# First full version of the raw-Bass two-layer kernel: sparse gated MLP with per-row magnitude cut, post-norm, gated FFN, post-norm

A Trainium2 kernel in raw Bass, reviewed for correctness before it was run.

## The reference

~~~python
import numpy as np
import jax
import jax.numpy as jnp
def _softmax(x, axis=-1):
    return jax.nn.softmax(x, axis=axis)
def _gelu(x):
    return jax.nn.gelu(x, approximate=True)
def _silu(x):
    return jax.nn.silu(x)
def _sigmoid(x):
    return jax.nn.sigmoid(x)
def _layernorm(x, axis=-1, eps=1e-05):
    m = jnp.mean(x, axis=axis, keepdims=True)
    v = jnp.var(x, axis=axis, keepdims=True)
    return (x - m) / jnp.sqrt(v + eps)
def _scatter_add(tgt, idx, src, axis=0):
    return tgt.at[idx].add(src)
def _segment_sum(src, seg, n):
    return jax.ops.segment_sum(src, seg, n)
kernel_name = 'mk_seq_postln_d1_jaxref_r8_1ee367'
def setup_inputs(seed: int=0):
    np.random.seed(seed)
    _w = jnp.asarray
    def _L0_attn_setup():
        import jax, jax.numpy as jnp
        import numpy as np
        K_FACTOR = 0.5
        key = jax.random.key(seed)
        k1, k2, k3, k4 = jax.random.split(key, 4)
        B, S, H, I = (1, 256, 512, 1376)
        x = jax.random.normal(k1, (B, S, H), dtype=jnp.float32)
        w_gate = jax.random.normal(k2, (I, H), dtype=jnp.float32) * 0.02
        w_up = jax.random.normal(k3, (I, H), dtype=jnp.float32) * 0.02
        w_down = jax.random.normal(k4, (H, I), dtype=jnp.float32) * 0.02
        return {'x': x, 'w_gate': w_gate, 'w_up': w_up, 'w_down': w_down}
    _L0_attn_in = _L0_attn_setup()
    def _L0_ffn_setup():
        import jax, jax.numpy as jnp
        import numpy as np
        HD, M = (512, 1792)
        key = jax.random.key(seed)
        k_x, k_g, k_u, k_d = jax.random.split(key, 4)
        scale = 1.0 / np.sqrt(HD)
        x = jax.random.normal(k_x, (4, 256, HD), dtype=jnp.float16)
        W_gate = jax.random.normal(k_g, (M, HD), dtype=jnp.float16) * jnp.float16(scale)
        W_up = jax.random.normal(k_u, (M, HD), dtype=jnp.float16) * jnp.float16(scale)
        W_down = jax.random.normal(k_d, (HD, M), dtype=jnp.float16) * jnp.float16(1.0 / np.sqrt(M))
        return {'x': x, 'W_gate': W_gate, 'W_up': W_up, 'W_down': W_down}
    _L0_ffn_in = _L0_ffn_setup()
    _d = {'L0_attn_x': _L0_attn_in['x'], 'L0_attn_w_gate': _L0_attn_in['w_gate'], 'L0_attn_w_up': _L0_attn_in['w_up'], 'L0_attn_w_down': _L0_attn_in['w_down'], 'L0_ffn_W_gate': _L0_ffn_in['W_gate'], 'L0_ffn_W_up': _L0_ffn_in['W_up'], 'L0_ffn_W_down': _L0_ffn_in['W_down']}
    _x0 = _d['L0_attn_x']
    _d['L0_attn_x'] = jax.random.normal(jax.random.fold_in(jax.random.key(seed), 1), (4, 256, 512), dtype=_x0.dtype)
    del _x0
    return _d
def reference(L0_attn_x, L0_attn_w_gate, L0_attn_w_up, L0_attn_w_down, L0_ffn_W_gate, L0_ffn_W_up, L0_ffn_W_down):
    def _L0_attn_ref(x, w_gate, w_up, w_down):
        import jax, jax.numpy as jnp
        import numpy as np
        K_FACTOR = 0.5
        s = jax.nn.silu(jnp.einsum('bsh,ih->bsi', x, w_gate))
        B, S, I = s.shape
        k = int(K_FACTOR * I)
        _, idx = jax.lax.top_k(-jnp.abs(s), k)
        flat = s.reshape(B * S, I)
        rows = jnp.arange(B * S)[:, None]
        flat = flat.at[rows, idx.reshape(B * S, k)].set(0.0)
        s = flat.reshape(B, S, I)
        s = s * jnp.einsum('bsh,ih->bsi', x, w_up)
        return jnp.einsum('bsi,hi->bsh', s, w_down)
    def _L0_ffn_ref(x, W_gate, W_up, W_down):
        import jax, jax.numpy as jnp
        import numpy as np
        HD, M = (512, 1792)
        gate = jnp.einsum('bsh,mh->bsm', x, W_gate)
        up = jnp.einsum('bsh,mh->bsm', x, W_up)
        h = jax.nn.silu(gate) * up
        out = jnp.einsum('bsm,hm->bsh', h, W_down)
        return out
    x = L0_attn_x
    x = _layernorm(x + _L0_attn_ref(x, L0_attn_w_gate, L0_attn_w_up, L0_attn_w_down), axis=-1)
    x = _layernorm(x + _L0_ffn_ref(x, L0_ffn_W_gate, L0_ffn_W_up, L0_ffn_W_down), axis=-1)
    return x
_drawn_inputs = setup_inputs
def setup_inputs(seed=0):
    import zlib
    import numpy as np
    out = dict(_drawn_inputs(seed))
    spreads = {}
    factors = {}
    for name, (base, spread) in spreads.items():
        noise = np.random.default_rng([zlib.crc32(name.encode()), seed]).standard_normal(out[name].shape)
        drawn = base * np.exp(spread * noise) if base else spread * noise
        out[name] = jnp.asarray(drawn.astype(out[name].dtype))
    for name, factor in factors.items():
        out[name] = (out[name] * factor).astype(out[name].dtype)
    return out
~~~

## The kernel

A first version; none has passed the check yet.

The kernel runs both layers on one core with hand-written semaphores. It splits fp32 operands into float32r high and low parts, so three fast matmuls stand in for one exact product. The cut that zeroes the 688 smallest |silu| values per row is found by four sign-count passes plus a top-16 lookup, with a bitwise search as fallback for any tile that misses. Layer one is pipelined over eight token tiles and layer two over fourteen hidden blocks per half, with layer-two weights and buffers placed over dead layer-one storage.

~~~python
import concourse.bass as bass
from concourse import mybir
from contextlib import ExitStack
def build(nc, x, w_gate, w_up, w_down, v_gate, v_up, v_down, out):
    f32, f32r = mybir.dt.float32, mybir.dt.float32r
    f16, i32, i8 = mybir.dt.float16, mybir.dt.int32, mybir.dt.int8
    ALU, ACT = mybir.AluOpType, mybir.ActivationFunctionType
    P = 128
    HD = x.shape[2]
    TOK = x.shape[0] * x.shape[1]
    NT = TOK // P
    KB = HD // P
    I = w_gate.shape[0]
    IB = -(-I // P)
    IW = [min(P, I - P * b) for b in range(IB)]
    CH = [(c, min(c + 512, I)) for c in range(0, I, 512)]
    NC_ = len(CH)
    GRP = [list(range(4 * g, min(4 * g + 4, IB))) for g in range(NC_)]
    ZERO = I // 2
    M2 = v_gate.shape[0]
    MB = M2 // P
    HALF = TOK // 2
    TH = HALF // P
    UP = 1024.0
    EPS = 1e-5
    START, SLOPE, AIM, NEAR = 0.782, 655.0, ZERO + 8, 7.5
    PASSES = 4
    xf = x.rearrange("b s h -> (b s) h")
    of = out.rearrange("b s h -> (b s) h")
    x2_dram = nc.dram_tensor("x2_scratch", [TOK, HD], f32).ap()
    ctx = ExitStack()
    with ctx:
        base = -(-nc.sbuf_base // 64) * 64
        at = [base]
        def place(name, shape, dt, size, offset=None):
            if offset is None:
                offset = at[0]
                at[0] += -(-size // 32) * 32
            return nc.alloc_sbuf_tensor_at(name, [P] + shape, dt, offset=offset), offset
        wg_hi, A0 = place("wg_hi", [KB, I], f32r, KB * I * 4)
        wg_lo, _ = place("wg_lo", [KB, I], f32r, KB * I * 4)
        wu_hi, B0 = place("wu_hi", [KB, I], f32r, KB * I * 4)
        wu_lo, _ = place("wu_lo", [KB, I], f32r, KB * I * 4)
        wd_hi, C0 = place("wd_hi", [IB, HD], f32r, IB * HD * 4)
        wd_lo, _ = place("wd_lo", [IB, HD], f32r, IB * HD * 4)
        x16, X0 = place("x16", [NT * 2 * HD], f16, NT * 2 * HD * 2)
        nat = [place("nat0", [2048], f32, 0, X0)[0], place("nat1", [2048], f32, 0, X0 + 8192)[0]]
        x_in = [place(f"x_in{i}", [HD], f32, HD * 4)[0] for i in range(2)]
        x_res, _ = place("x_res", [HD], f32, HD * 4)
        x2, _ = place("x2", [HD], f32, HD * 4)
        xt_hi = [place(f"xt_hi{i}", [KB, P], f32r, HD * 4)[0] for i in range(2)]
        xt_lo = [place(f"xt_lo{i}", [KB, P], f32r, HD * 4)[0] for i in range(2)]
        s0, S0 = place("s0", [I], f32, I * 4)
        s1, _ = place("s1", [I], f32, I * 4)
        a0, _ = place("a0", [I], f32, I * 4)
        a1, _ = place("a1", [I], f32, I * 4)
        s_buf, a_buf = [s0, s1], [a0, a1]
        h_buf, _ = place("h_buf", [I], f32, I * 4)
        ht_hi = [place(f"ht_hi{i}", [4, P], f32r, 2048)[0] for i in range(2)]
        ht_lo = [place(f"ht_lo{i}", [4, P], f32r, 2048)[0] for i in range(2)]
        signs, _ = place("signs", [I], i8, I)
        ident, _ = place("ident", [P], f32, P * 4)
        ident16, _ = place("ident16", [P], f16, P * 2)
        rank, _ = place("rank", [17], f32, 17 * 4)
        top, _ = place("top", [16], f32, 64)
        small, _ = place("small", [64], f32, 256)
        ints, _ = place("ints", [8], i32, 32)
        nat.append(place("nat2", [2048], f32, 8192)[0])
        assert at[0] <= nc.sbuf_usable_end, (at[0], nc.sbuf_usable_end)
        ng, _ = place("ng", [MB, HD], f16, 0, A0)
        nu, _ = place("nu", [MB, HD], f16, 0, A0 + MB * HD * 2)
        nd, _ = place("nd", [KB, M2], f16, 0, A0 + 2 * MB * HD * 2)
        vgu, _ = place("vgu", [2 * KB, M2], f16, 0, B0)
        res = [place(f"res{j}", [HD], f32, 0, B0 + 2 * KB * M2 * 2 + j * HD * 4)[0] for j in range(TH)]
        vd, _ = place("vd", [MB, HD], f32r, 0, C0)
        C1 = C0 + MB * HD * 4
        h2_hi = [place(f"h2_hi{i}", [HALF], f32r, 0, C1 + i * 2048)[0] for i in range(2)]
        h2_lo = [place(f"h2_lo{i}", [HALF], f32r, 0, C1 + 4096 + i * 2048)[0] for i in range(2)]
        sg = [place(f"sg{i}", [HALF], f32, 0, C1 + 8192 + i * 2048)[0] for i in range(2)]
        h2 = [place(f"h2{i}", [HALF], f32, 0, C1 + 12288 + i * 2048)[0] for i in range(2)]
        x2t, _ = place("x2t", [2, KB, TOK], f16, 0, S0)
        cols = iter(range(64))
        def col(n=1):
            c = [next(cols) for _ in range(n)]
            return small[:, c[0]:c[-1] + 1]
        half_c, one_c, good, keep, below, cnt, jj, jok = (col() for _ in range(8))
        abs_sum, sign_sum, err, far, step, neg_t, unit, unit2 = (col() for _ in range(8))
        start_c, unit_c, unit2_c, aim_c, minus_c = (col() for _ in range(5))
        pos_t = [col(), col()]
        stats, mv, rstd, var_e = col(6), col(2), col(), col()
        stats2, mv2, rstd2, var_e2 = col(6), [col(2) for _ in range(TH)], col(TH), col(TH)
        tie_m, le = col(), col()
        bit, found, tried, gain, n_good = (ints[:, i:i + 1] for i in range(5))
        def bank(name):
            return ctx.enter_context(nc.psum_tensor(name, [P, 512], f32))
        gu = [bank(f"gu{i}") for i in range(3)]
        tp = [bank(f"tp{i}") for i in range(3)]
        dn = bank("dn")
        xb = bank("xb")
        g2, u2, t2gu, t2d = gu[0], gu[1], gu[2], xb
        acc = [tp[0], tp[1], tp[2], dn]
        sem = {}
        def S(name):
            if name not in sem:
                sem[name] = ctx.enter_context(nc.semaphore(name))
            return sem[name]
        CR = {"u_mul": 3, "h_done": 3, "sel_done": 1, "y_done": 1, "ht_lo": 3, "d_mm": 2, "x2_saved": 16}
        def done(name, n):
            return n + CR.get(name, 0)
        STEPS = NT - 2
        def steps(eng, step_fn):
            with eng.Fori(0, STEPS - 1, 2) as i:
                step_fn(i, 0)
                step_fn(i + 1, 1)
            step_fn(STEPS, 0)
            step_fn(STEPS + 1, 1)
        def steps2(eng, fn, between=lambda: None, after=lambda half: None):
            for q in range(2):
                fn(q, q % 2, True)
            with eng.Fori(2, MB - 3, 2) as i:
                fn(i, 0, True)
                fn(i + 1, 1, True)
            fn(MB - 2, 0, False)
            between()
            fn(MB - 1, 1, False)
            after(0)
            for q in range(2):
                fn(MB + q, q, False)
            with eng.Fori(MB + 2, 2 * MB - 3, 2) as i:
                fn(i, 0, False)
                fn(i + 1, 1, False)
            fn(2 * MB - 2, 0, False)
            fn(2 * MB - 1, 1, False)
            after(1)
        def is_last(t, k):
            return isinstance(t, int) and t >= NT - k
        def nat_rows(src, b):
            return src[P * b:P * b + IW[b], :]
        NSLAB = 10
        def slab_view(n):
            return nat[n % 3]
        def prologue_groups():
            for w in range(2):
                for b in range(IB):
                    yield ("gu", w, b)
            for hb in range(KB):
                for g in range(NC_):
                    yield ("d", hb, g)
        GROUPS = list(prologue_groups())
        N_WG, N_WU, N_ALL = IB, 2 * IB, len(GROUPS)
        def slab_of(g):
            return 3 * g[1] + g[2] // 4 if g[0] == "gu" else 6 + g[1]
        last_group_of_slab = {slab_of(g): n for n, g in enumerate(GROUPS)}
        def group_dst(g):
            n = GROUPS.index(g)
            if g[0] == "gu":
                hi, lo = ((wg_hi, wg_lo), (wu_hi, wu_lo))[g[1]]
                b = g[2]
                c = slice(P * b, P * b + IW[b])
                src = tp[n % 3][:, :].rearrange("p (k c) -> p k c", k=KB)[:, :, 0:IW[b]]
                return hi[:, :, c], lo[:, :, c], src
            bl = GRP[g[2]]
            c = slice(P * g[1], P * g[1] + P)
            src = tp[n % 3][:, 0:P * len(bl)].rearrange("p (k c) -> p k c", c=P)
            return wd_hi[:, bl[0]:bl[-1] + 1, c], wd_lo[:, bl[0]:bl[-1] + 1, c], src
        vg_v = v_gate.rearrange("(m p) h -> p m h", p=P)
        vu_v = v_up.rearrange("(m p) h -> p m h", p=P)
        vd_v = v_down.rearrange("(b p) m -> p b m", p=P)
        NG_SPLIT = [0, 2, 7, MB]
        block = ctx.enter_context(nc.Block())
        @block.sync
        def _(eng):
            eng.nop().then_inc(S("x2_saved"), 16)
            for t in range(2):
                if t:
                    eng.wait_ge(S("x_loaded"), 16 * t)
                eng.dma_start(x_in[t][:, :], xf[P * t:P * t + P, :]).then_inc(S("x_loaded"), 16)
            for n in range(NSLAB):
                if n >= 3:
                    eng.wait_ge(S("w_tr"), last_group_of_slab[n - 3] + 1)
                dst, s = slab_view(n), S(f"slab{n}")
                if n < 6:
                    src = (w_gate, w_up)[n // 3]
                    bl = GRP[n % 3]
                    full = [b for b in bl if IW[b] == P]
                    eng.dma_start(dst[:, 0:HD * len(full)].rearrange("p (b h) -> p b h", h=HD),
                                  src[P * full[0]:P * full[-1] + P, :].rearrange("(b p) h -> p b h", p=P)
                                  ).then_inc(s, 16)
                    for b in bl[len(full):]:
                        o = HD * (b - bl[0])
                        eng.dma_start(dst[0:IW[b], o:o + HD], nat_rows(src, b)).then_inc(s, 16)
                else:
                    hb = n - 6
                    eng.dma_start(dst[:, 0:I], w_down[P * hb:P * hb + P, :]).then_inc(s, 16)
            def body(t, more):
                if more:
                    eng.wait_ge(S("x_tr"), t + 1)
                    eng.wait_ge(S("x_loaded"), 16 * t + 32)
                    dst = x_in_all(t)
                    eng.dma_start(dst, xf[bass.ds(t * P + 2 * P, P), :]).then_inc(S("x_loaded"), 16)
                eng.wait_ge(S("y_done"), t + 1)
                eng.dma_start(x_res[:, :], xf[bass.ds(t * P, P), :]).then_inc(S("xr_loaded"), 16)
                eng.wait_ge(S("x2_done"), t + 1)
                eng.dma_start(x2_dram[bass.ds(t * P, P), :], x2[:, :]).then_inc(S("x2_saved"), 16)
            def x_in_all(t):
                return x_in[par[0]][:, :]
            par = [0]
            with eng.Fori(0, STEPS - 1, 2) as i:
                for k in range(2):
                    par[0] = k
                    body(i + k, True)
            body(NT - 2, False)
            eng.wait_ge(S("g_mm"), 3 * NT)
            for n, (lo, hi) in enumerate(zip(NG_SPLIT, NG_SPLIT[1:])):
                eng.dma_start(ng[:, lo:hi, :], vg_v[:, lo:hi, :]).then_inc(S(f"n2_{n}"), 16)
                eng.dma_start(nu[:, lo:hi, :], vu_v[:, lo:hi, :]).then_inc(S(f"n2_{n}"), 16)
                if n == 0:
                    eng.dma_start(nd[:, :, :], vd_v).then_inc(S("nd"), 16)
            body(NT - 1, False)
            eng.wait_ge(S("x2_saved"), 16 * (NT + 1))
            eng.wait_ge(S("u_mm"), 3 * NT)
            for j in range(TH):
                eng.dma_start(res[j][:, :], x2_dram[P * j:P * j + P, :]).then_inc(S("res"), 16)
            for half in range(2):
                for j in range(TH):
                    t = TH * half + j
                    eng.wait_ge(S("o_done"), t + 1)
                    eng.dma_start(of[P * t:P * t + P, :], res[j][:, :]).then_inc(S("out"), 16)
                if half == 0:
                    eng.wait_ge(S("out"), 16 * TH)
                    for j in range(TH):
                        t = TH + j
                        eng.dma_start(res[j][:, :], x2_dram[P * t:P * t + P, :]).then_inc(S("res"), 16)
            eng.wait_ge(S("out"), 16 * NT)
        @block.gpsimd
        def _(eng):
            eng.memset(ident[:, :], 0.0)
            eng.memset(ident16[:, :], 0.0)
            eng.memset(half_c, -0.5)
            eng.memset(one_c, 1.0)
            eng.memset(minus_c, -1.0)
            eng.memset(start_c, -START / I)
            eng.memset(unit_c, -0.5 * START / I / SLOPE)
            eng.memset(unit2_c, -0.5 * 0.85 * START / I / SLOPE)
            eng.memset(aim_c, float(I - 2 * AIM))
            for k in range(17):
                eng.memset(rank[:, k:k + 1], float(k - 1))
            eng.drain()
            for m in (ident, ident16):
                eng.affine_select(out=m[:, :], in_=m[:, :], compare_op=ALU.not_equal, fill=1.0,
                                  base=0, pattern=[[-1, P]], channel_multiplier=1)
            eng.drain()
            eng.nop().then_inc(S("consts"), 1)
            def search(t, p):
                eng.wait_ge(S("abs_done"), t + 1)
                eng.tensor_tensor(unit, abs_sum, unit_c, ALU.mult)
                eng.tensor_tensor(unit2, abs_sum, unit2_c, ALU.mult)
                eng.tensor_tensor(neg_t, abs_sum, start_c, ALU.mult).then_inc(S("thr"), 1)
                eng.drain()
                for n in range(PASSES):
                    eng.wait_ge(S("counted"), t * PASSES + n + 1)
                    eng.tensor_tensor(err, sign_sum, aim_c, ALU.subtract)
                    eng.drain()
                    eng.tensor_scalar(far, err, err, 4 * NEAR * NEAR, ALU.mult, ALU.is_gt)
                    eng.tensor_scalar(step, err, unit if n < 2 else unit2, None, ALU.mult)
                    eng.drain()
                    last = n == PASSES - 1
                    ins = eng.tensor_scalar(neg_t, step, far, neg_t, ALU.mult, ALU.add)
                    if last:
                        eng.drain()
                        if p is not None:
                            eng.wait_ge(S("sel_done"), t)
                        ins = eng.tensor_tensor(pos_t[parity[0]], neg_t, minus_c, ALU.mult)
                    ins.then_inc(S("thr"), 1)
                    eng.drain()
            parity = [0]
            search(0, None)
            def step_fn(t, p):
                if not is_last(t, 1):
                    parity[0] = 1 - p
                    search(t + 1, p)
                eng.wait_ge(S("var_done"), t + 1)
                eng.tensor_tensor(rstd, var_e, half_c, ALU.pow).then_inc(S("rstd"), 1)
            steps(eng, step_fn)
            for t in range(NT):
                eng.wait_ge(S("var2_done"), t + 1)
                j = t % TH
                eng.tensor_tensor(rstd2[:, j:j + 1], var_e2[:, j:j + 1], half_c, ALU.pow).then_inc(S("rstd2"), 1)
        @block.scalar
        def _(eng):
            def x_hi(t, p):
                eng.wait_ge(S("x_tr"), t + 1)
                eng.activation(xt_hi[p][:, :, :], xb[:, :].rearrange("p (k c) -> p k c", k=KB),
                               ACT.Copy).then_inc(S("xt_hi"), 1)
            def weights_hi(n):
                hi, _, src = group_dst(GROUPS[n])
                eng.wait_ge(S("w_tr"), n + 1)
                eng.activation(hi, src, ACT.Copy).then_inc(S("w_hi"), 1)
            def silu(t, p, c):
                lo, hi = CH[c]
                eng.wait_ge(S("g_mm"), 3 * t + c + 1)
                eng.activation(s_buf[p][:, lo:hi], gu[c][:, 0:hi - lo], ACT.Silu).then_inc(S("g_act"), 1)
            def absolute(t, p):
                eng.wait_ge(S("g_act"), 3 * t + 3)
                eng.activation(a_buf[p][:, :], s_buf[p][:, :], ACT.Abs,
                               accum_out=abs_sum).then_inc(S("abs_done"), 1)
            def count(t, p, n):
                eng.wait_ge(S("thr"), t * (PASSES + 1) + n + 1)
                eng.wait_ge(S("abs_done"), t + 1)
                eng.activation(signs[:, :], a_buf[p][:, :], ACT.Sign, bias=neg_t,
                               accum_out=sign_sum).then_inc(S("counted"), 1)
            def h_hi(t, g, b):
                eng.wait_ge(S("ht_tr"), 3 * t + g + 1)
                eng.wait_ge(S("d_mm"), 3 * t + g + 1)
                w = P * len(GRP[g])
                eng.activation(ht_hi[b][:, 0:len(GRP[g]), :],
                               tp[g][:, 0:w].rearrange("p (k c) -> p k c", c=P),
                               ACT.Copy).then_inc(S("ht_hi"), 1)
            x_hi(0, 0)
            x_hi(1, 1)
            for n in range(N_WG):
                weights_hi(n)
            for c in range(NC_):
                silu(0, 0, c)
            absolute(0, 0)
            for n in range(N_WG, N_ALL):
                k = n - N_WG
                if k % 3 == 0 and k // 3 < PASSES:
                    count(0, 0, k // 3)
                weights_hi(n)
            def step_fn(t, p):
                q = 1 - p
                if not is_last(t, 1):
                    eng.wait_ge(S("h_done"), 3 * t + 3)
                    for c in range(NC_):
                        silu(t + 1, q, c)
                    absolute(t + 1, q)
                    count(t + 1, q, 0)
                    count(t + 1, q, 1)
                if not is_last(t, 2):
                    eng.wait_ge(S("u_mm"), 3 * t + 3)
                    x_hi(t + 2, p)
                h_hi(t, 0, p)
                h_hi(t, 1, q)
                if not is_last(t, 1):
                    count(t + 1, q, 2)
                h_hi(t, 2, p)
                if not is_last(t, 1):
                    count(t + 1, q, 3)
            steps(eng, step_fn)
            def x2t_copy(t):
                eng.wait_ge(S("x2t_tr"), t + 1)
                src = t2gu[:, :].bitcast(f16).rearrange("p (j c) -> p j c", c=P)
                eng.activation(x2t[:, :, :, P * t:P * t + P].rearrange("p a k c -> p (a k) c"), src,
                               ACT.Copy).then_inc(S("x2t_ev"), 1)
            def vgu_copy(m):
                eng.wait_ge(S("vgu_tr"), m + 1)
                src = t2gu[:, :].bitcast(f16).rearrange("p (j c) -> p j c", c=P)
                eng.activation(vgu[:, :, bass.ds(m * P, P)], src, ACT.Copy).then_inc(S("vgu_ev"), 1)
            def gate2(q, p):
                eng.wait_ge(S("g2_mm"), q + 1)
                if not (isinstance(q, int) and q < 2):
                    eng.wait_ge(S("h2_done"), q - 1)
                eng.activation(sg[p][:, :], g2[:, :], ACT.Silu, scale=1.0 / UP).then_inc(S("sg_done"), 1)
            def h2_high(q, p):
                eng.wait_ge(S("h2_done"), q + 1)
                if not (isinstance(q, int) and q < 2):
                    eng.wait_ge(S("dn_mm"), 4 * q - 4)
                eng.activation(h2_hi[p][:, :], h2[p][:, :], ACT.Copy).then_inc(S("h2_hi"), 1)
            eng.wait_ge(S("h_done"), done("h_done", 3 * NT))
            for t in range(TH):
                x2t_copy(t)
            vgu_copy(0)
            vgu_copy(1)
            eng.wait_ge(S("d_mm"), done("d_mm", 3 * NT))
            def step2(q, p, more):
                gate2(q, p)
                if more:
                    vgu_copy(q + 2)
                h2_high(q, p)
            steps2(eng, step2, lambda: [x2t_copy(t) for t in range(TH, NT)])
        @block.vector
        def _(eng):
            v = nc.vector
            for name, n in CR.items():
                if name in ("u_mul", "h_done", "sel_done", "y_done", "ht_lo"):
                    eng.nop().then_inc(S(name), n)
            def x_low(t, p):
                eng.wait_ge(S("xt_hi"), t + 1)
                v.tensor_tensor(xt_lo[p][:, :, :], xb[:, :].rearrange("p (k c) -> p k c", k=KB),
                                xt_hi[p][:, :, :], ALU.subtract).then_inc(S("xt_lo"), 1)
            def weights_lo(n):
                hi, lo, src = group_dst(GROUPS[n])
                eng.wait_ge(S("w_hi"), n + 1)
                v.tensor_tensor(lo, src, hi, ALU.subtract).then_inc(S("w_lo"), 1)
            def select(t, p):
                a = a_buf[p]
                eng.wait_ge(S("thr"), t * (PASSES + 1) + PASSES + 1)
                eng.wait_ge(S("abs_done"), t + 1)
                v.tensor_scalar(h_buf[:, :], a[:, :], pos_t[p], None, ALU.is_lt, ALU.add, accum_out=cnt)
                eng.drain()
                v.scalar_tensor_tensor(h_buf[:, :], a[:, :], pos_t[p], a[:, :], ALU.is_lt, ALU.mult)
                eng.drain()
                v.tensor_scalar(jj, cnt, float(ZERO + 1), None, ALU.subtract)
                v.max(top[:, 0:8], h_buf[:, :])
                eng.drain()
                v.tensor_scalar(jok, jj, 14.5, None, ALU.is_le)
                v.match_replace(h_buf[:, :], top[:, 0:8], h_buf[:, :], -1.0)
                eng.drain()
                v.max(top[:, 8:16], h_buf[:, :])
                eng.drain()
                v.scalar_tensor_tensor(h_buf[:, 0:16], rank[:, 1:17], jj, top[:, :], ALU.is_equal,
                                       ALU.mult, accum_out=keep)
                v.scalar_tensor_tensor(h_buf[:, 16:32], rank[:, 0:16], jj, top[:, :], ALU.is_equal,
                                       ALU.mult, accum_out=below)
                eng.drain()
                v.tensor_scalar(good, keep, below, jok, ALU.is_gt, ALU.mult).then_inc(S("sel_done"), 1)
            def up_times_s(t, p, c):
                lo, hi = CH[c]
                eng.wait_ge(S("u_mm"), 3 * t + c + 1)
                eng.wait_ge(S("abs_done"), t + 1)
                v.tensor_tensor(s_buf[p][:, lo:hi], gu[c][:, 0:hi - lo], s_buf[p][:, lo:hi],
                                ALU.mult).then_inc(S("u_mul"), 1)
            def settle(t, p):
                a, found_f = a_buf[p], found.bitcast(f32)
                eng.wait_ge(S("flag_mm"), t + 1)
                v.tensor_copy(n_good[0:1, :], xb[0:1, 0:1]).then_inc(S("flag_read"), 1)
                eng.drain()
                n = eng.value_load(n_good[0:1, :], min_val=0, max_val=P)
                with eng.If(n != P):
                    v.memset(bit.bitcast(f32), 2.0)
                    v.memset(found, 0)
                    eng.drain()
                    with eng.Fori(0, 31):
                        v.tensor_tensor(tried, found, bit, ALU.bitwise_or)
                        eng.drain()
                        v.tensor_scalar(h_buf[:, :], a[:, :], tried.bitcast(f32), None, ALU.is_lt,
                                        ALU.add, accum_out=cnt)
                        eng.drain()
                        v.tensor_scalar(le, cnt, ZERO - 0.5, None, ALU.is_le)
                        eng.drain()
                        v.tensor_scalar(gain, bit, le, None, ALU.mult)
                        eng.drain()
                        v.tensor_tensor(found, found, gain, ALU.bitwise_or)
                        v.tensor_scalar(bit, bit, 1, None, ALU.logical_shift_right)
                        eng.drain()
                    v.tensor_scalar(h_buf[:, :], a[:, :], found_f, None, ALU.is_lt, ALU.add, accum_out=cnt)
                    eng.drain()
                    v.tensor_scalar(tie_m, cnt, -1.0, float(ZERO), ALU.mult, ALU.add)
                    v.tensor_scalar(h_buf[:, :], a[:, :], found_f, None, ALU.is_equal)
                    eng.drain()
                    v.tensor_tensor_scan(h_buf[:, :], h_buf[:, :], h_buf[:, :], 0.0, ALU.add, ALU.max)
                    eng.drain()
                    v.tensor_scalar(h_buf[:, :], h_buf[:, :], tie_m, None, ALU.is_le)
                    eng.drain()
                    v.scalar_tensor_tensor(h_buf[:, :], a[:, :], found_f, h_buf[:, :], ALU.is_equal, ALU.mult)
                    eng.drain()
                    v.scalar_tensor_tensor(a[:, :], h_buf[:, :], -3e38, a[:, :], ALU.mult, ALU.add)
                    v.tensor_copy(keep, found_f)
                    eng.drain()
                with eng.Else():
                    eng.nop()
            def hidden(t, p, c):
                lo, hi = CH[c]
                v.scalar_tensor_tensor(h_buf[:, lo:hi], a_buf[p][:, lo:hi], keep, s_buf[p][:, lo:hi],
                                       ALU.is_ge, ALU.mult).then_inc(S("h_done"), 1)
            def h_low(t, g, b):
                eng.wait_ge(S("ht_hi"), 3 * t + g + 1)
                w, n = P * len(GRP[g]), len(GRP[g])
                v.tensor_tensor(ht_lo[b][:, 0:n, :], tp[g][:, 0:w].rearrange("p (k c) -> p k c", c=P),
                                ht_hi[b][:, 0:n, :], ALU.subtract).then_inc(S("ht_lo"), 1)
            def norm(t):
                eng.wait_ge(S("d_mm"), done("d_mm", 3 * t + 3))
                eng.wait_ge(S("xr_loaded"), 16 * t + 16)
                eng.wait_ge(S("x2_saved"), 16 * t + 16)
                v.tensor_tensor(x2[:, :], dn[:, :], x_res[:, :], ALU.add).then_inc(S("y_done"), 1)
                eng.drain()
                v.bn_stats(stats, x2[:, :])
                eng.drain()
                v.bn_aggr(mv, stats)
                eng.drain()
                v.tensor_scalar(var_e, mv[:, 1:2], EPS, None, ALU.add).then_inc(S("var_done"), 1)
                eng.wait_ge(S("rstd"), t + 1)
                v.tensor_scalar(x2[:, :], x2[:, :], mv[:, 0:1], rstd, ALU.subtract, ALU.mult
                                ).then_inc(S("x2_done"), 1)
                eng.drain()
                hi = x16[:, bass.ds(t * 2 * HD, HD)]
                lo = x16[:, bass.ds(t * 2 * HD + HD, HD)]
                v.tensor_scalar(hi, x2[:, :], UP, None, ALU.mult)
                eng.drain()
                v.scalar_tensor_tensor(lo, x2[:, :], UP, hi, ALU.mult, ALU.subtract).then_inc(S("x16"), 1)
            x_low(0, 0)
            x_low(1, 1)
            for n in range(N_WU):
                weights_lo(n)
            eng.wait_ge(S("consts"), 1)
            select(0, 0)
            for n in range(N_WU, N_ALL):
                weights_lo(n)
            def step_fn(t, p):
                q = 1 - p
                up_times_s(t, p, 0)
                up_times_s(t, p, 1)
                settle(t, p)
                eng.drain()
                hidden(t, p, 0)
                hidden(t, p, 1)
                up_times_s(t, p, 2)
                eng.drain()
                hidden(t, p, 2)
                if not is_last(t, 2):
                    x_low(t + 2, p)
                h_low(t, 0, p)
                h_low(t, 1, q)
                h_low(t, 2, p)
                if not is_last(t, 1):
                    select(t + 1, q)
                norm(t)
            steps(eng, step_fn)
            def vd_copy(m):
                eng.wait_ge(S("vd_tr"), m + 1)
                v.tensor_copy(vd[:, bass.ds(m, 1), :].rearrange("p a c -> p (a c)"),
                              t2d[:, 0:HD // 2].bitcast(f16)).then_inc(S("vd_ev"), 1)
            def h2_mul(q, p):
                eng.wait_ge(S("sg_done"), q + 1)
                eng.wait_ge(S("u2_mm"), q + 1)
                if not (isinstance(q, int) and q < 2):
                    eng.wait_ge(S("h2_hi"), q - 1)
                v.scalar_tensor_tensor(h2[p][:, :], u2[:, :], 1.0 / UP, sg[p][:, :], ALU.mult,
                                       ALU.mult).then_inc(S("h2_done"), 1)
            def h2_low(q, p):
                eng.wait_ge(S("h2_hi"), q + 1)
                v.tensor_tensor(h2_lo[p][:, :], h2[p][:, :], h2_hi[p][:, :],
                                ALU.subtract).then_inc(S("h2_lo"), 1)
            in_half = [0]
            def step2(q, p, more):
                if in_half[0] == 0:
                    vd_copy(q)
                h2_mul(q, p)
                h2_low(q, p)
            def finish(half):
                in_half[0] = 1
                for j in range(TH):
                    t = TH * half + j
                    eng.wait_ge(S("dn_mm"), 4 * MB * (half + 1) - TH + j + 1)
                    if j == 0:
                        eng.wait_ge(S("res"), 16 * TH * (half + 1))
                    v.tensor_tensor(res[j][:, :], acc[j][:, :], res[j][:, :], ALU.add).then_inc(S("y2_done"), 1)
                    eng.drain()
                    v.bn_stats(stats2, res[j][:, :])
                    eng.drain()
                    v.bn_aggr(mv2[j], stats2)
                    eng.drain()
                    v.tensor_scalar(var_e2[:, j:j + 1], mv2[j][:, 1:2], EPS, None, ALU.add
                                    ).then_inc(S("var2_done"), 1)
                for j in range(TH):
                    t = TH * half + j
                    eng.wait_ge(S("rstd2"), t + 1)
                    v.tensor_scalar(res[j][:, :], res[j][:, :], mv2[j][:, 0:1], rstd2[:, j:j + 1],
                                    ALU.subtract, ALU.mult).then_inc(S("o_done"), 1)
            steps2(eng, step2, after=finish)
        @block.tensor
        def _(eng):
            eng.nop().then_inc(S("d_mm"), CR["d_mm"])
            def x_transpose(t, p):
                eng.wait_ge(S("x_loaded"), 16 * t + 16)
                if isinstance(t, int) and t < 2:
                    if t:
                        eng.wait_ge(S("xt_lo"), t)
                else:
                    eng.wait_ge(S("flag_read"), t - 1)
                for k in range(KB):
                    ins = eng.transpose(xb[:, P * k:P * k + P], x_in[p][:, P * k:P * k + P], ident[:, :])
                ins.then_inc(S("x_tr"), 1)
            def weights_transpose(n):
                g = GROUPS[n]
                s = slab_of(g)
                src, bk = slab_view(s), tp[n % 3]
                eng.wait_ge(S(f"slab{s}"), 32 if s < 6 and s % 3 == 2 else 16)
                if n >= 3:
                    eng.wait_ge(S("w_lo"), n - 2)
                if g[0] == "gu":
                    b = g[2]
                    o, w = HD * (b % 4), IW[b]
                    for k in range(KB):
                        ins = eng.transpose(bk[:, P * k:P * k + w], src[0:w, o + P * k:o + P * k + P],
                                            ident[0:w, 0:w])
                else:
                    for k, b in enumerate(GRP[g[2]]):
                        ins = eng.transpose(bk[0:IW[b], P * k:P * k + P], src[:, P * b:P * b + IW[b]],
                                            ident[:, :])
                ins.then_inc(S("w_tr"), 1)
            def project(p, hi, lo, c):
                a, b = CH[c]
                n = 3 * KB
                i = 0
                for k in range(KB):
                    for xt, w in ((xt_hi[p], hi), (xt_hi[p], lo), (xt_lo[p], hi)):
                        ins = eng.matmul(gu[c][:, 0:b - a], xt[:, k, :], w[:, k, a:b],
                                         start=(i == 0), stop=(i == n - 1))
                        i += 1
                return ins
            def gate(t, p):
                eng.wait_ge(S("xt_lo"), t + 1)
                for c in range(NC_):
                    if isinstance(t, int) and t == 0:
                        eng.wait_ge(S("w_lo"), GRP[c][-1] + 1)
                    else:
                        eng.wait_ge(S("u_mul"), 3 * t + c - 2)
                    project(p, wg_hi, wg_lo, c).then_inc(S("g_mm"), 1)
            def up(t, p, c):
                if not is_last(t, 1):
                    eng.wait_ge(S("g_act"), 3 * t + 3 + c + 1)
                else:
                    eng.wait_ge(S("u_mul"), done("u_mul", 3 * t - 3 + c + 1))
                project(p, wu_hi, wu_lo, c).then_inc(S("u_mm"), 1)
            def h_transpose(t, g):
                eng.wait_ge(S("h_done"), done("h_done", 3 * t + g + 1))
                eng.wait_ge(S("ht_lo"), 3 * t + g + 1)
                for k, b in enumerate(GRP[g]):
                    ins = eng.transpose(tp[g][0:IW[b], P * k:P * k + P], h_buf[:, P * b:P * b + IW[b]],
                                        ident[:, :])
                ins.then_inc(S("ht_tr"), 1)
            def down(t, g, b_):
                eng.wait_ge(S("ht_lo"), done("ht_lo", 3 * t + g + 1))
                if g == 0:
                    eng.wait_ge(S("y_done"), t + 1)
                for k, b in enumerate(GRP[g]):
                    w = IW[b]
                    hi, lo = ht_hi[b_][0:w, k, :], ht_lo[b_][0:w, k, :]
                    eng.matmul(dn[:, :], hi, wd_hi[0:w, b, :], start=(b == 0), stop=False)
                    eng.matmul(dn[:, :], hi, wd_lo[0:w, b, :], start=False, stop=False)
                    ins = eng.matmul(dn[:, :], lo, wd_hi[0:w, b, :], start=False, stop=(b == IB - 1))
                ins.then_inc(S("d_mm"), 1)
            eng.wait_ge(S("consts"), 1)
            x_transpose(0, 0)
            x_transpose(1, 1)
            for n in range(N_WG):
                weights_transpose(n)
            gate(0, 0)
            for n in range(N_WG, N_ALL):
                weights_transpose(n)
            eng.wait_ge(S("w_lo"), N_ALL)
            def step_fn(t, p):
                q = 1 - p
                if not is_last(t, 1):
                    gate(t + 1, q)
                up(t, p, 0)
                eng.wait_ge(S("sel_done"), done("sel_done", t + 1))
                eng.matmul(xb[0:1, 0:1], good, one_c, start=True, stop=True).then_inc(S("flag_mm"), 1)
                up(t, p, 1)
                up(t, p, 2)
                if not is_last(t, 2):
                    x_transpose(t + 2, p)
                h_transpose(t, 0)
                h_transpose(t, 1)
                down(t, 0, p)
                h_transpose(t, 2)
                down(t, 1, q)
                down(t, 2, p)
            steps(eng, step_fn)
            def x2t_transpose(t):
                eng.wait_ge(S("x16"), t + 1)
                if 0 < t:
                    eng.wait_ge(S("x2t_ev"), t)
                if t == TH:
                    eng.wait_ge(S("vgu_ev"), MB)
                bk = t2gu[:, :].bitcast(f16)
                for j in range(2 * KB):
                    ins = eng.transpose(bk[:, P * j:P * j + P],
                                        x16[:, t * 2 * HD + P * j:t * 2 * HD + P * j + P], ident16[:, :])
                ins.then_inc(S("x2t_tr"), 1)
            def vgu_transpose(m):
                if isinstance(m, int) and m == 0:
                    eng.wait_ge(S("x2t_ev"), TH)
                else:
                    eng.wait_ge(S("vgu_ev"), m)
                bk = t2gu[:, :].bitcast(f16)
                for w, src in enumerate((ng, nu)):
                    for k in range(KB):
                        o = (w * KB + k) * P
                        ins = eng.transpose(bk[:, o:o + P],
                                            src[:, bass.ds(m, 1), P * k:P * k + P].rearrange("p a c -> p (a c)"),
                                            ident16[:, :])
                ins.then_inc(S("vgu_tr"), 1)
            def vd_transpose(m):
                if not (isinstance(m, int) and m == 0):
                    eng.wait_ge(S("vd_ev"), m)
                bk = t2d[:, :].bitcast(f16)
                for hb in range(KB):
                    ins = eng.transpose(bk[:, P * hb:P * hb + P], nd[:, hb, bass.ds(m * P, P)], ident16[:, :])
                ins.then_inc(S("vd_tr"), 1)
            def gate_up2(q, m, half):
                tok = slice(half * HALF, half * HALF + HALF)
                for w, bk in enumerate((g2, u2)):
                    if not (isinstance(q, int) and q == 0):
                        eng.wait_ge(S(("sg_done", "h2_done")[w]), q)
                    for k in range(KB):
                        for part in range(2):
                            ins = eng.matmul(bk[:, :], vgu[:, w * KB + k, bass.ds(m * P, P)],
                                             x2t[:, part, k, tok], start=(k + part == 0),
                                             stop=(k == KB - 1 and part == 1))
                    ins.then_inc(S(("g2_mm", "u2_mm")[w]), 1)
            def down2(q, m, p, first, last):
                eng.wait_ge(S("h2_lo"), q + 1)
                for j in range(TH):
                    if first and q:
                        eng.wait_ge(S("y2_done"), j + 1)
                    c = slice(P * j, P * j + P)
                    rhs = vd[:, bass.ds(m, 1), :].rearrange("p a c -> p (a c)")
                    eng.matmul(acc[j][:, :], h2_hi[p][:, c], rhs, start=first, stop=False)
                    eng.matmul(acc[j][:, :], h2_lo[p][:, c], rhs, start=False, stop=last
                               ).then_inc(S("dn_mm"), 1)
            for t in range(TH):
                x2t_transpose(t)
            loads = {0: 0, NG_SPLIT[1]: 1, NG_SPLIT[2]: 2}
            eng.wait_ge(S("n2_0"), 32)
            vgu_transpose(0)
            vgu_transpose(1)
            eng.wait_ge(S("vgu_ev"), 1)
            gate_up2(0, 0, 0)
            eng.wait_ge(S("nd"), 16)
            eng.wait_ge(S("n2_1"), 32)
            eng.wait_ge(S("y_done"), done("y_done", NT))
            def step2(q, p, more):
                first_half = in_half[0] == 0
                m = q if first_half else q - MB
                if more:
                    vgu_transpose(q + 2)
                if first_half:
                    vd_transpose(q)
                if not (isinstance(q, int) and q == 2 * MB - 1):
                    if isinstance(q, int) and q == MB - 1:
                        eng.wait_ge(S("x2t_ev"), NT)
                        gate_up2(q + 1, 0, 1)
                        in_half[0] = 1
                    else:
                        if first_half:
                            eng.wait_ge(S("vgu_ev"), q + 2)
                        gate_up2(q + 1, m + 1, 0 if first_half else 1)
                if first_half:
                    eng.wait_ge(S("vd_ev"), q + 1)
                down2(q, m, p, isinstance(q, int) and q in (0, MB),
                      isinstance(q, int) and q in (MB - 1, 2 * MB - 1))
                if isinstance(q, int) and q == 1:
                    eng.wait_ge(S("n2_2"), 32)
            in_half = [0]
            steps2(eng, step2, between=lambda: [x2t_transpose(t) for t in range(TH, NT)])
_INS = ['L0_attn_x', 'L0_attn_w_gate', 'L0_attn_w_up', 'L0_attn_w_down',
        'L0_ffn_W_gate', 'L0_ffn_W_up', 'L0_ffn_W_down']
_OUTS = [((4, 256, 512), 'float32')]
def kernel(**inputs):
    import numpy as _np
    import concourse.bacc as _bacc
    from concourse import mybir as _mybir
    from concourse.bass_utils import run_bass_kernel_spmd as _run
    nc = _bacc.Bacc("TRN2", target_bir_lowering=False, num_devices=1)
    arrays, args = {}, []
    for name in _INS:
        a = _np.ascontiguousarray(inputs[name])
        arrays[f"in_{name}_dram"] = a
        args.append(nc.dram_tensor(f"in_{name}_dram", a.shape, _mybir.dt.from_np(a.dtype), kind="ExternalInput").ap())
    for i, (shape, dtype) in enumerate(_OUTS):
        dt = _mybir.dt.from_np(_np.dtype(dtype))
        args.append(nc.dram_tensor(f"out_{i}_dram", shape, dt, kind="ExternalOutput").ap())
    build(nc, *args)
    r = _run(nc, [arrays], core_ids=[0])
    return r.results[0]["out_0_dram"]
~~~

## The check

The check is the build for the chip, then a run in the instruction-level simulator with its race detector on. The run must end, and the outputs must be finite and agree with the reference within bounds. The ways it can end:

A. it passes
B. a data race: two accesses to the same memory (SBUF, PSUM or DRAM) that nothing orders, a PSUM bank conflict among them
C. a semaphore race: a wait that different increments can meet, or an increment or clear that is not ordered with a wait and can change what the wait sees
D. deadlock or hang: instructions wait on each other for ever, whether the build finds the cycle, the simulator stops, or the run times out
E. NaN or inf turns up in an output or on the way
F. wrong values: finite, but they differ from the reference by more than the check allows
G. a read of memory that was never written or still holds another tile's data, or an access out of bounds
H. the build refuses the kernel: no space, an operand or instruction that the hardware rules do not allow, or a check of the builder such as low-precision accumulation
I. the chip stops the program with an error

## The review, before the run

**Space.** Placed buffers total 212,384 bytes per partition. The Trainium skill's SBUF page puts usable space at about 208 KiB (212,992), which leaves 608 bytes for `nc.sbuf_base`. This is tight but should fit. The overlays fit too:
- `ng`/`nu`/`nd` take 43,008 of 44,032.
- `vgu` plus `res` take 36,864 of 44,032.
- `vd` plus the h2 buffers take exactly 45,056.
- `x2t` takes 16,384 and stops before `a1`.

`small` uses 57 of 64 columns, and all eight PSUM banks are used.

**Overlay ordering.**
- `x16` over `nat0`/`nat1`: vector reaches `norm(0)` only after every `weights_lo`, hence after every transpose.
- `ng` loads wait `g_mm` 24, and `res` loads wait `u_mm` 24.
- `x2t` waits `h_done` 27.
- Scalar and vector both wait `d_mm` 26 before writing the old `wd` area.

**`gu` banks.** `gate(t+1)` waits `u_mul >= 3t+c+1`. With credit 3, that means `up_times_s(t-1,c)` has finished. `gate(1)` passes on credit alone, but `eng.wait_ge(S("w_lo"), N_ALL)` already puts it after `silu(0,c)` in scalar order. `up(t,c)` waits for `silu(t+1,c)`, and the last tile waits for `up_times_s(6,c)` instead.

**`tp`, `ht`, `dn`.** `ht` buffers alternate on 3t+g. `h_hi` waits `d_mm >= 3t+g+1` with credit 2, so the down step two earlier is finished. `h_transpose` waits for the previous tile's `h_low` on that bank. `down(t,0)` waits for `norm(t-1)` through `y_done`.

**`xb`.** The flag matmul follows `gate(t+1)`, which waited `xt_lo >= t+2`. The next transpose waits `flag_read`. `good` is rewritten only after `settle` waited `flag_mm`.

**Search handshake.** `thr` rises five times per tile and `counted` four. `pos_t` is doubled, and `sel_done >= t` with credit 1 means `select(t-2)` is done. `neg_t` changes only after `counted`. `abs_sum` is rewritten only after scalar has passed the previous tile's counts.

**Deadlock.** In step t, scalar blocks on gpsimd's search. Gpsimd first needs `var_done` from `norm(t-1)`, which needs only work from step t-1. `h_hi(t,2)` needs `down(t,0)`, which PE issues before `h_transpose(t,2)`. No cycle was found.

**Layer two.** `sg`, `h2`, `h2_hi` and `h2_lo` are each protected two blocks back. For example, `dn_mm >= 4q-4` covers `down2(q-2)`. `finish` waits 53+j and 109+j, which match the last block of each half. The second half's first matmul waits `y2_done`. `t2gu` is handed back to `x2t` after `vgu_ev` 14.

**DMA semaphores.** Groups in flight together (`slab2`, `slab5`, `n2_*`, `res`, `out`) are waited on only at their full totals. `x_loaded`, `xr_loaded` and `x2_saved` have one transfer outstanding at a time.

**Uninitialised reads.** Block 10 has 96 rows, yet `h_hi` and the `wd` copies read 128 partitions. Earlier full transposes wrote those PSUM bytes, so they are stale but finite, and the matmuls slice `0:w`. Full-bank reads in layer two follow full writes.

**Numerics.** The target count is 696 ± 7, so `jj` is 0 to 14 and `keep`/`below` are ranks 689/688. The strict comparison rejects ties. The fallback finds the 688th smallest value bit by bit and zeroes ties in index order, as `top_k` does. Scaling by 1024 keeps the fp16 high part in the low thousands. Same-engine reads after writes on vector have drains or semaphore chains.

**Bounds.** `Fori(0, 5, 2)` gives 0, 2, 4, so the farthest row load ends at 1024. `vgu` block 13 ends at 1792.

**Least trust.** Builder acceptance is the weakest point:
- the 608-byte margin;
- `eng.If(n != P)` with a nested `Fori`;
- `pow` in a gpsimd `tensor_tensor`;
- the nop that raises `x2_saved` by 16 before any DMA uses it. The Trainium skill's DMA page says a DMA semaphore should be dedicated and zero at first use. The count is still unambiguous, because the nop precedes every transfer in sync's order.

A second doubt is strided but disjoint accesses, such as `vgu_copy(q+2)` beside `gate_up2(q+1)`. These are safe if the detector compares exact bytes.

Chances: A 57%, B 9%, C 5%, D 5%, E 2%, F 7%, G 3%, H 11%, I 1%.

Forecast: A

## The result

The version passed the check.

## Why

The version passed. No earlier try and no run with a part removed is shown, so what follows is argued from the code.

**`gu` banks.** Vector adds three credits to `u_mul` at its start. In a step, `gate(t + 1, q)` comes before `up(t, p, 0)`, so from t = 1 on the bank last held tile t-1's up product. The wait `3 * t + c - 2`, taken at tile t+1, is 3t+c+1. Minus the credit it is 3(t-1)+c+1, which is exactly `up_times_s(t-1, c)`. It is not the sole guard: PE's earlier `h_transpose(t-1, 2)` waited for `h_done`, which vector raises after `up_times_s(t-1, 2)`. `up` then waits for `g_act` at `3 * t + 3 + c + 1`, so the gate value has left the bank. The last tile has no next gate and takes the other branch.

**`ht` buffers.** They alternate over 3t+g, and `h_hi` waits `d_mm` at `3 * t + g + 1` with credit 2. That means 3t+g-1 real down groups, so the group two back is finished.

**Bank `xb`.** It serves the x transposes, the one-element flag and later `t2d`. `x_transpose(t + 2)` waits `flag_read` at t+1. The flag matmul of tile t follows a gate that waited `xt_lo` for the tile then in the bank. In the last step no new tile remains.

**Hand-over to layer two.** `ng`, `nu` and `nd` load after `g_mm` reaches 24, and `res` after `u_mm` reaches 24. `x2t` and `vgu` are written after `h_done` reaches 27. The old `wd` area is written after `d_mm` reaches 26. `dn` becomes `acc[3]`, and `eng.wait_ge(S("y_done"), done("y_done", NT))` holds PE until the last `norm` has read it. The read is guarded a second time: `down2(0)` waits `h2_lo`, which vector raises after that `norm`.

**Layer-two buffers.** `dn_mm` rises once per token tile, four per block, because only the second matmul carries the increment. `4 * q - 4` therefore covers every matmul of block q-2. The `h2_done` wait beside it implies the same order, since PE issues `gate_up2(q)` after `down2(q-2)`. The second half's first matmul into each bank waits `y2_done`.

**Search.** `thr` rises five times per tile and `counted` four. `pos_t` is doubled, and `sel_done >= t` less its credit leaves t-1 selects, so tile t-2 has finished with the slot reused.

**Selection.** A row is left alone when its count lies within 7 of 696, so `jj` is 0 to 14. `jok` tests only the upper end. The lower end is closed by the sums: at `jj` = -1, `keep` is 0 and cannot exceed `below`, and further down both are 0. Such rows make `n` differ from 128 and send the tile to the bitwise search.

**Uninitialised reads.** Block 10 has 96 rows, but earlier full transposes wrote all 128 partitions of each `tp` bank. The down matmuls slice `0:w`.

**Space.** The placed buffers sum to 212,384 bytes, and the assertion on `nc.sbuf_usable_end` held.

**Not settled.** Nothing shows whether any tile entered the `eng.If(n != P)` body; its values may be untested. The actual slack in SBUF and the distance from the error bound are not shown. That the strided, disjoint accesses of `vgu` are compared by exact bytes is consistent with the pass but was not isolated.

## On a chip

Not run on a chip. The Trainium skill's page on ScalarE activation LUTs says table results are not fp32-exact, so values near the cut may rank differently from the reference, and nothing shown measures the float32r split on silicon. The PSUM page says that bank collisions and wrong accumulation bits show up as an error status or as wrong data; the code's semaphore waits, queue order and `start` flags have to guard against both.

## The review in hindsight

The forecast was right. What supported it was turning waits, with any credit taken off, into counts of real events: `gate(t+1)` on `u_mul`, `h_hi` on `d_mm`, `pos_t` on `sel_done`, and the dead-storage waits at 24, 26 and 27.

Two steps were thinner than the rest. "Same-engine reads after writes on vector have drains or semaphore chains" was stated in one sentence without walking the chains, and ScalarE was left out. There `absolute` waits on its own `g_act` and `count` on its own `abs_done`, which closes that side.

The selection check gave the range of `jj` but did not say what rejects a negative `jj`, since `jok` has no lower test. The zero sum in `keep` does that, since `below` is then at least 0.

The explanation for `gate(1)` is true, but the line it quotes is not the only order. The last prologue transposes wait `w_lo` at `n - 2`, which already places PE after `silu(0, c)`.

The 11% on a build refusal was a fair reserve, because nothing shown could settle what the builder accepts.

## What to carry to other kernels

When a semaphore starts with a credit, subtract the credit from every wait and name the exact read or write that the remainder proves finished, with the first and last trips done separately. When a bank or buffer passes to a second phase, find for each old reader the wait that the new writer makes. Where a fast path has a fallback, check that each way of missing the window really reaches the fallback, and do not take a pass as evidence that the fallback ran.
